# Re-wrapping of long statements in the feed-forward scalar program, the second-attention weight loads and the gate-logit step

A Trainium2 kernel in raw Bass, reviewed for correctness before it was run.

## The reference

~~~python
import numpy as np
import jax
import jax.numpy as jnp
def _softmax(x, axis=-1):
    return jax.nn.softmax(x, axis=axis)
def _gelu(x):
    return jax.nn.gelu(x, approximate=True)
def _silu(x):
    return jax.nn.silu(x)
def _sigmoid(x):
    return jax.nn.sigmoid(x)
def _layernorm(x, axis=-1, eps=1e-05):
    m = jnp.mean(x, axis=axis, keepdims=True)
    v = jnp.var(x, axis=axis, keepdims=True)
    return (x - m) / jnp.sqrt(v + eps)
def _scatter_add(tgt, idx, src, axis=0):
    return tgt.at[idx].add(src)
def _segment_sum(src, seg, n):
    return jax.ops.segment_sum(src, seg, n)
kernel_name = 'mk_sandwich_d2_jaxref_r8_a190e8'
def setup_inputs(seed: int=0):
    np.random.seed(seed)
    _w = jnp.asarray
    def _L0_attn_setup():
        import jax, jax.numpy as jnp
        import numpy as np
        NUM_HEADS = 1
        LN_EPS = 1e-05
        key = jax.random.key(seed)
        ks = jax.random.split(key, 4)
        B, L, D = (8, 512, 128)
        x = jax.random.normal(ks[0], (B, L, D), dtype=jnp.float32)
        qkv_w = jax.random.normal(ks[1], (3 * D, D), dtype=jnp.float32) * np.float32(np.sqrt(1.0 / D))
        qkv_b = jnp.zeros((3 * D,), dtype=jnp.float32)
        proj_w = jax.random.normal(ks[2], (D, D), dtype=jnp.float32) * np.float32(np.sqrt(1.0 / D))
        proj_b = jnp.zeros((D,), dtype=jnp.float32)
        return {'x': x, 'norm_w': jnp.ones((D,), dtype=jnp.float32), 'norm_b': jnp.zeros((D,), dtype=jnp.float32), 'qkv_w': qkv_w, 'qkv_b': qkv_b, 'proj_w': proj_w, 'proj_b': proj_b}
    _L0_attn_in = _L0_attn_setup()
    def _L0_ffn_setup():
        import jax, jax.numpy as jnp
        import numpy as np
        EPS = 1e-08
        def _ternary_linear(x, w):
            alpha = jnp.mean(jnp.abs(w))
            w_t = jnp.sign(w) * (jnp.abs(w) > 0.5 * alpha).astype(w.dtype)
            w_q = w + jax.lax.stop_gradient(w_t - w)
            d = x.shape[-1]
            rms = jnp.sqrt(jnp.sum(x * x, axis=-1, keepdims=True)) / jnp.sqrt(jnp.asarray(d, x.dtype))
            x_norm = x / (rms + EPS)
            return jnp.einsum('bsd,fd->bsf', x_norm, w_q)
        key = jax.random.key(seed)
        k1, k2, k3 = jax.random.split(key, 3)
        d_model, d_ff = (128, 512)
        B, S = (4, 512)
        x = jax.random.normal(k1, (B, S, d_model), dtype=jnp.float32)
        w_up = jax.random.normal(k2, (d_ff, d_model), dtype=jnp.float32) * 0.02
        w_down = jax.random.normal(k3, (d_model, d_ff), dtype=jnp.float32) * 0.02
        return {'x': x, 'w_up': w_up, 'w_down': w_down}
    _L0_ffn_in = _L0_ffn_setup()
    def _L1_attn_setup():
        import jax, jax.numpy as jnp
        import numpy as np
        HIDDEN = 128
        HEADS = 16
        HEAD_DIM = HIDDEN // HEADS
        ROPE_BASE = 10000.0
        def _rope_cos_sin(seq_len, dim):
            inv_freq = 1.0 / ROPE_BASE ** (jnp.arange(0, dim, 2, dtype=jnp.float32) / dim)
            t = jnp.arange(seq_len, dtype=jnp.float32)
            freqs = jnp.einsum('i,j->ij', t, inv_freq)
            emb = jnp.concatenate([freqs, freqs], axis=-1)
            return (jnp.cos(emb), jnp.sin(emb))
        def _apply_rope(x, cos, sin):
            x1, x2 = (x[..., 0::2], x[..., 1::2])
            c = cos[..., :x1.shape[-1]]
            s = sin[..., :x1.shape[-1]]
            return jnp.concatenate([x1 * c - x2 * s, x1 * s + x2 * c], axis=-1)
        key = jax.random.key(seed)
        ks = jax.random.split(key, 9)
        B, S = (4, 256)
        lim = 1.0 / np.sqrt(HIDDEN)
        def lin(kw, kb):
            W = jax.random.uniform(kw, (HIDDEN, HIDDEN), jnp.float32, -lim, lim)
            b = jax.random.uniform(kb, (HIDDEN,), jnp.float32, -lim, lim)
            return (W, b)
        Wq, bq = lin(ks[0], ks[1])
        Wk, bk = lin(ks[2], ks[3])
        Wv, bv = lin(ks[4], ks[5])
        Wo, bo = lin(ks[6], ks[7])
        x = jax.random.normal(ks[8], (B, S, HIDDEN), jnp.float32)
        return {'x': x, 'Wq': Wq, 'bq': bq, 'Wk': Wk, 'bk': bk, 'Wv': Wv, 'bv': bv, 'Wo': Wo, 'bo': bo}
    _L1_attn_in = _L1_attn_setup()
    def _L1_ffn_setup():
        import math
        import jax, jax.numpy as jnp
        import numpy as np
        E = 24
        def layer_norm(x, w, b, eps=1e-06):
            m = x.mean(-1, keepdims=True)
            v = x.var(-1, keepdims=True)
            return (x - m) / jnp.sqrt(v + eps) * w + b
        def top2_dispatch(x, Wg, C):
            logits = x @ Wg
            gates = jax.nn.softmax(logits, axis=-1)
            idx1 = jnp.argmax(gates, axis=-1)
            m1 = jax.nn.one_hot(idx1, E, dtype=x.dtype)
            masked = jnp.where(m1 > 0, -jnp.inf, logits)
            idx2 = jnp.argmax(masked, axis=-1)
            m2 = jax.nn.one_hot(idx2, E, dtype=x.dtype)
            loc1 = jnp.cumsum(m1, axis=0) - m1
            loc2 = jnp.cumsum(m2, axis=0) - m2 + jnp.sum(m1, axis=0, keepdims=True)
            m1 = m1 * (loc1 < C)
            m2 = m2 * (loc2 < C)
            g1 = jnp.sum(gates * m1, axis=-1)
            g2 = jnp.sum(gates * m2, axis=-1)
            denom = jnp.maximum(g1 + g2, 1e-09)
            g1, g2 = (g1 / denom, g2 / denom)
            p1 = jnp.sum(loc1 * m1, axis=-1).astype(jnp.int32)
            p2 = jnp.sum(loc2 * m2, axis=-1).astype(jnp.int32)
            c1 = g1[:, None, None] * m1[:, :, None] * jax.nn.one_hot(p1, C, dtype=x.dtype)[:, None, :]
            c2 = g2[:, None, None] * m2[:, :, None] * jax.nn.one_hot(p2, C, dtype=x.dtype)[:, None, :]
            combine = c1 + c2
            dispatch = (combine > 0).astype(x.dtype)
            return (combine, dispatch)
        def moe_apply(x, combine, dispatch, W, b):
            disp = jnp.einsum('sec,sd->ecd', dispatch, x)
            h = jnp.einsum('ecd,edf->ecf', disp, W) + b[:, None, :]
            return jnp.einsum('sec,ecf->sf', combine, h)
        b, seq, d_in, d_hid = (4, 256, 128, 512)
        ks = jax.random.split(jax.random.key(seed), 6)
        s = 0.02
        return {'x': jax.random.normal(ks[0], (b, seq, d_in), dtype=jnp.float32), 'Wg': jax.random.normal(ks[1], (d_in, E), dtype=jnp.float32) * s, 'W1': jax.random.normal(ks[2], (E, d_in, d_hid), dtype=jnp.float32) * s, 'b1': jnp.zeros((E, d_hid), dtype=jnp.float32), 'W2': jax.random.normal(ks[3], (E, d_hid, d_in), dtype=jnp.float32) * s, 'b2': jnp.zeros((E, d_in), dtype=jnp.float32), 'ln_hid_w': jnp.ones((4, d_hid), dtype=jnp.float32), 'ln_hid_b': jnp.zeros((4, d_hid), dtype=jnp.float32), 'ln_out_w': jnp.ones((d_in,), dtype=jnp.float32), 'ln_out_b': jnp.zeros((d_in,), dtype=jnp.float32)}
    _L1_ffn_in = _L1_ffn_setup()
    _d = {'L0_attn_x': _L0_attn_in['x'], 'L0_attn_norm_w': _L0_attn_in['norm_w'], 'L0_attn_norm_b': _L0_attn_in['norm_b'], 'L0_attn_qkv_w': _L0_attn_in['qkv_w'], 'L0_attn_qkv_b': _L0_attn_in['qkv_b'], 'L0_attn_proj_w': _L0_attn_in['proj_w'], 'L0_attn_proj_b': _L0_attn_in['proj_b'], 'L0_ffn_w_up': _L0_ffn_in['w_up'], 'L0_ffn_w_down': _L0_ffn_in['w_down'], 'L1_attn_Wq': _L1_attn_in['Wq'], 'L1_attn_bq': _L1_attn_in['bq'], 'L1_attn_Wk': _L1_attn_in['Wk'], 'L1_attn_bk': _L1_attn_in['bk'], 'L1_attn_Wv': _L1_attn_in['Wv'], 'L1_attn_bv': _L1_attn_in['bv'], 'L1_attn_Wo': _L1_attn_in['Wo'], 'L1_attn_bo': _L1_attn_in['bo'], 'L1_ffn_Wg': _L1_ffn_in['Wg'], 'L1_ffn_W1': _L1_ffn_in['W1'], 'L1_ffn_b1': _L1_ffn_in['b1'], 'L1_ffn_W2': _L1_ffn_in['W2'], 'L1_ffn_b2': _L1_ffn_in['b2'], 'L1_ffn_ln_hid_w': _L1_ffn_in['ln_hid_w'], 'L1_ffn_ln_hid_b': _L1_ffn_in['ln_hid_b'], 'L1_ffn_ln_out_w': _L1_ffn_in['ln_out_w'], 'L1_ffn_ln_out_b': _L1_ffn_in['ln_out_b']}
    _x0 = _d['L0_attn_x']
    _d['L0_attn_x'] = jax.random.normal(jax.random.fold_in(jax.random.key(seed), 1), (4, 1024, 128), dtype=_x0.dtype)
    del _x0
    return _d
def reference(L0_attn_x, L0_attn_norm_w, L0_attn_norm_b, L0_attn_qkv_w, L0_attn_qkv_b, L0_attn_proj_w, L0_attn_proj_b, L0_ffn_w_up, L0_ffn_w_down, L1_attn_Wq, L1_attn_bq, L1_attn_Wk, L1_attn_bk, L1_attn_Wv, L1_attn_bv, L1_attn_Wo, L1_attn_bo, L1_ffn_Wg, L1_ffn_W1, L1_ffn_b1, L1_ffn_W2, L1_ffn_b2, L1_ffn_ln_hid_w, L1_ffn_ln_hid_b, L1_ffn_ln_out_w, L1_ffn_ln_out_b):
    def _L0_attn_ref(x, norm_w, norm_b, qkv_w, qkv_b, proj_w, proj_b):
        import jax, jax.numpy as jnp
        import numpy as np
        NUM_HEADS = 1
        LN_EPS = 1e-05
        B, L, D = x.shape
        H = NUM_HEADS
        mu = jnp.mean(x, axis=-1, keepdims=True)
        var = jnp.mean(jnp.square(x - mu), axis=-1, keepdims=True)
        h = (x - mu) / jnp.sqrt(var + LN_EPS) * norm_w + norm_b
        qkv = h @ qkv_w.T + qkv_b
        qkv = qkv.reshape(B * H, L // H, 3, D)
        q, k, v = (qkv[..., 0, :], qkv[..., 1, :], qkv[..., 2, :])
        scale = np.float32(1.0 / np.sqrt(L // H))
        w = jax.nn.softmax(jnp.einsum('ncq,nck->nqk', q, k * scale), axis=2)
        a = jnp.einsum('nqk,nck->ncq', w, v)
        a = a.reshape(B, L, D)
        return a @ proj_w.T + proj_b + x
    def _L0_ffn_ref(x, w_up, w_down):
        import jax, jax.numpy as jnp
        import numpy as np
        EPS = 1e-08
        def _ternary_linear(x, w):
            alpha = jnp.mean(jnp.abs(w))
            w_t = jnp.sign(w) * (jnp.abs(w) > 0.5 * alpha).astype(w.dtype)
            w_q = w + jax.lax.stop_gradient(w_t - w)
            d = x.shape[-1]
            rms = jnp.sqrt(jnp.sum(x * x, axis=-1, keepdims=True)) / jnp.sqrt(jnp.asarray(d, x.dtype))
            x_norm = x / (rms + EPS)
            return jnp.einsum('bsd,fd->bsf', x_norm, w_q)
        h = jax.nn.gelu(_ternary_linear(x, w_up), approximate=False)
        return _ternary_linear(h, w_down)
    def _L1_attn_ref(x, Wq, bq, Wk, bk, Wv, bv, Wo, bo):
        import jax, jax.numpy as jnp
        import numpy as np
        HIDDEN = 128
        HEADS = 16
        HEAD_DIM = HIDDEN // HEADS
        ROPE_BASE = 10000.0
        def _rope_cos_sin(seq_len, dim):
            inv_freq = 1.0 / ROPE_BASE ** (jnp.arange(0, dim, 2, dtype=jnp.float32) / dim)
            t = jnp.arange(seq_len, dtype=jnp.float32)
            freqs = jnp.einsum('i,j->ij', t, inv_freq)
            emb = jnp.concatenate([freqs, freqs], axis=-1)
            return (jnp.cos(emb), jnp.sin(emb))
        def _apply_rope(x, cos, sin):
            x1, x2 = (x[..., 0::2], x[..., 1::2])
            c = cos[..., :x1.shape[-1]]
            s = sin[..., :x1.shape[-1]]
            return jnp.concatenate([x1 * c - x2 * s, x1 * s + x2 * c], axis=-1)
        B, S, _ = x.shape
        scale = HEAD_DIM ** (-0.5)
        def proj(W, b):
            y = jnp.einsum('bsd,ed->bse', x, W) + b
            return y.reshape(B, S, HEADS, HEAD_DIM).transpose(0, 2, 1, 3)
        q = proj(Wq, bq)
        k = proj(Wk, bk)
        v = proj(Wv, bv)
        cos, sin = _rope_cos_sin(S, HEAD_DIM)
        cos = cos[None, None]
        sin = sin[None, None]
        q = _apply_rope(q, cos, sin) * scale
        k = _apply_rope(k, cos, sin)
        attn = jnp.einsum('bhsd,bhtd->bhst', q, k)
        attn = jax.nn.softmax(attn, axis=-1)
        out = jnp.einsum('bhst,bhtd->bhsd', attn, v)
        out = out.transpose(0, 2, 1, 3).reshape(B, S, HIDDEN)
        return jnp.einsum('bsd,ed->bse', out, Wo) + bo
    def _L1_ffn_ref(x, Wg, W1, b1, W2, b2, ln_hid_w, ln_hid_b, ln_out_w, ln_out_b):
        import math
        import jax, jax.numpy as jnp
        import numpy as np
        E = 24
        def layer_norm(x, w, b, eps=1e-06):
            m = x.mean(-1, keepdims=True)
            v = x.var(-1, keepdims=True)
            return (x - m) / jnp.sqrt(v + eps) * w + b
        def top2_dispatch(x, Wg, C):
            logits = x @ Wg
            gates = jax.nn.softmax(logits, axis=-1)
            idx1 = jnp.argmax(gates, axis=-1)
            m1 = jax.nn.one_hot(idx1, E, dtype=x.dtype)
            masked = jnp.where(m1 > 0, -jnp.inf, logits)
            idx2 = jnp.argmax(masked, axis=-1)
            m2 = jax.nn.one_hot(idx2, E, dtype=x.dtype)
            loc1 = jnp.cumsum(m1, axis=0) - m1
            loc2 = jnp.cumsum(m2, axis=0) - m2 + jnp.sum(m1, axis=0, keepdims=True)
            m1 = m1 * (loc1 < C)
            m2 = m2 * (loc2 < C)
            g1 = jnp.sum(gates * m1, axis=-1)
            g2 = jnp.sum(gates * m2, axis=-1)
            denom = jnp.maximum(g1 + g2, 1e-09)
            g1, g2 = (g1 / denom, g2 / denom)
            p1 = jnp.sum(loc1 * m1, axis=-1).astype(jnp.int32)
            p2 = jnp.sum(loc2 * m2, axis=-1).astype(jnp.int32)
            c1 = g1[:, None, None] * m1[:, :, None] * jax.nn.one_hot(p1, C, dtype=x.dtype)[:, None, :]
            c2 = g2[:, None, None] * m2[:, :, None] * jax.nn.one_hot(p2, C, dtype=x.dtype)[:, None, :]
            combine = c1 + c2
            dispatch = (combine > 0).astype(x.dtype)
            return (combine, dispatch)
        def moe_apply(x, combine, dispatch, W, b):
            disp = jnp.einsum('sec,sd->ecd', dispatch, x)
            h = jnp.einsum('ecd,edf->ecf', disp, W) + b[:, None, :]
            return jnp.einsum('sec,ecf->sf', combine, h)
        bsz, seq, d = x.shape
        H = 4
        n = seq // H
        S = bsz * n
        C = math.ceil(2 * S / E)
        xg = x.reshape(bsz, H, n, d).transpose(1, 0, 2, 3).reshape(H, S, d)
        def per_group(xf, lw, lb):
            combine, dispatch = top2_dispatch(xf, Wg, C)
            h = moe_apply(xf, combine, dispatch, W1, b1)
            h = layer_norm(h, lw, lb)
            h = jax.nn.relu(h)
            return moe_apply(h, combine, dispatch, W2, b2)
        out = jax.vmap(per_group)(xg, ln_hid_w, ln_hid_b)
        out = out.reshape(H, bsz, n, d).transpose(1, 0, 2, 3).reshape(bsz, seq, d)
        return layer_norm(out + x, ln_out_w, ln_out_b)
    x = L0_attn_x
    x = x + _layernorm(_L0_attn_ref(_layernorm(x, axis=-1), L0_attn_norm_w, L0_attn_norm_b, L0_attn_qkv_w, L0_attn_qkv_b, L0_attn_proj_w, L0_attn_proj_b), axis=-1)
    x = x + _layernorm(_L0_ffn_ref(_layernorm(x, axis=-1), L0_ffn_w_up, L0_ffn_w_down), axis=-1)
    x = x + _layernorm(_L1_attn_ref(_layernorm(x, axis=-1), L1_attn_Wq, L1_attn_bq, L1_attn_Wk, L1_attn_bk, L1_attn_Wv, L1_attn_bv, L1_attn_Wo, L1_attn_bo), axis=-1)
    x = x + _layernorm(_L1_ffn_ref(_layernorm(x, axis=-1), L1_ffn_Wg, L1_ffn_W1, L1_ffn_b1, L1_ffn_W2, L1_ffn_b2, L1_ffn_ln_hid_w, L1_ffn_ln_hid_b, L1_ffn_ln_out_w, L1_ffn_ln_out_b), axis=-1)
    return x
_drawn_inputs = setup_inputs
def setup_inputs(seed=0):
    import zlib
    import numpy as np
    out = dict(_drawn_inputs(seed))
    spreads = {'L0_attn_norm_w': (1.0, 0.2),
     'L0_attn_norm_b': (0.0, 0.1),
     'L0_attn_qkv_b': (0.0, 0.1),
     'L0_attn_proj_b': (0.0, 0.1),
     'L1_ffn_b1': (0.0, 0.1),
     'L1_ffn_b2': (0.0, 0.332),
     'L1_ffn_ln_hid_w': (1.0, 0.6),
     'L1_ffn_ln_hid_b': (0.0, 0.8),
     'L1_ffn_ln_out_w': (1.0, 0.2),
     'L1_ffn_ln_out_b': (0.0, 0.1)}
    factors = {'L1_attn_bq': 8.0, 'L1_attn_bk': 8.0}
    for name, (base, spread) in spreads.items():
        noise = np.random.default_rng([zlib.crc32(name.encode()), seed]).standard_normal(out[name].shape)
        drawn = base * np.exp(spread * noise) if base else spread * noise
        out[name] = jnp.asarray(drawn.astype(out[name].dtype))
    for name, factor in factors.items():
        out[name] = (out[name] * factor).astype(out[name].dtype)
    return out
~~~

## The kernel before

This version passed the check below.

Parts that the change does not touch are left out, as marked.

~~~python
from contextlib import ExitStack
import numpy as np
import concourse.bass as bass
from concourse import mybir
F32 = mybir.dt.float32
BF16 = mybir.dt.bfloat16
I32 = mybir.dt.int32
ALU = mybir.AluOpType
ACT = mybir.ActivationFunctionType
AX = mybir.AxisListType
P = 128
B, L, D = 4, 1024, 128
T = B * L // P
TB = L // P
FF = 512
FC = FF // P
CH = 512
NCH = B * L // CH
EPS = 1e-5
LN_EPS = 1e-6
HEADS, HD = 16, 8
NQ = HEADS // 4
class Chain:
    def __init__(self, engine, sem):
        self.engine, self.sem, self.n = engine, sem, 0
    def mark(self, op):
        op.then_inc(self.sem, 1)
        self.n += 1
# ... lines 29 to 45 left out
def clear_semaphores(pool, R):
    for s in R.pop("used", ()):
        pool.sem_clear(s)
def rsqrt(nc, chain, v, y, t, scale, eps):
    chain.run(nc.vector.tensor_scalar(v, v, scale, eps, ALU.mult, ALU.add))
    chain.run(nc.vector.tensor_scalar(t.bitcast(I32), v.bitcast(I32), 1, None, ALU.logical_shift_right))
# ... lines 52 to 56 left out
def first_attention(nc, R, A):
    with ExitStack() as ctx:
        sb = lambda n, s, d=F32: ctx.enter_context(nc.sbuf_tensor(n, s, d))
        pb = lambda n: ctx.enter_context(nc.psum_tensor(n, [P, 512], F32))
        used = []
        sem = lambda n: used.append(ctx.enter_context(nc.semaphore(n))) or used[-1]
        X, ident, ones = R["X"], R["ident"], R["ones"]
        Y = sb("a_y", [P, T, D])
        Z = sb("a_z", [P, T, D + 4])
        ZT = sb("a_zt", [P, B * L])
# ... lines 67 to 78 left out
        W = sb("a_w", [P, B, P])
# ... lines 80 to 110 left out
        def _(act):
# ... lines 112 to 117 left out
            for b in range(B):
# ... lines 119 to 121 left out
                nc.scalar.activation(r2[:, tb], v128[:, tb], ACT.Sqrt, bias=R["c_eps2"],
                                     scale=(1.0 + EPS) / D).then_inc(std_done, 1)
            for k in range(2 * B):
                act.wait_ge(zt_mm, k + 1)
                nc.scalar.copy(ZT[:, k * CH:(k + 1) * CH], pT[k % 2][:]).then_inc(zt_done, 1)
            for b in range(B):
                act.wait_ge(nm_done, b + 1)
                nc.scalar.activation(W[:, b, :], pW[b][:, 0:P], ACT.Exp, bias=nm[:, b:b + 1],
                                     scale=1.0 / 32.0, accum_out=den[:, b:b + 1]).then_inc(exp_done, 1)
            def std(b):
                tb = slice(b * TB, (b + 1) * TB)
                act.wait_ge(var_done, B + b + 1)
                nc.scalar.activation(r1[:, tb], v128[:, tb], ACT.Sqrt, bias=R["c_eps"],
                                     scale=1.0 / D).then_inc(std_done, 1)
            def normed(b):
                act.wait_ge(nmr_done, b + 1)
# ... lines 138 to 148 left out
        def _(pool):
            nc.gpsimd.memset(R["c_eps"], EPS).then_inc(ones_done, 1)
            nc.gpsimd.memset(R["c_eps2"], EPS * EPS).then_inc(ones_done, 1)
            nc.gpsimd.memset(R["c_ln_eps"], LN_EPS).then_inc(ones_done, 1)
# ... lines 153 to 170 left out
        def _(v):
            c = Chain(v, vs)
            def fold_weights():
# ... lines 174 to 183 left out
                v.wait_ge(folded, 2)
                c.mark(nc.vector.tensor_scalar(bvb[:], ones[:], bvf[:], None, ALU.mult))
            def thresholds():
                v.wait_ge(abs_mm, 1)
                c.mark(nc.vector.tensor_scalar(thr[:, 0:2], pM[:, 0:2], 0.5 / (D * FF), None, ALU.mult))
                c.mark(nc.vector.tensor_scalar(thr[:, 2:4], pM[:, 0:2], -0.5 / (D * FF), None, ALU.mult))
            def ternary():
                for w, out, k in ((up, R["up_t"], 0), (dn, R["down_t"], 1)):
                    c.run(nc.vector.tensor_scalar(pk[:], w[:], thr[:, 2 + k:3 + k], None, ALU.is_lt))
                    c.run(nc.vector.scalar_tensor_tensor(out[:], w[:], thr[:, k:k + 1], pk[:],
                                                         ALU.is_gt, ALU.subtract))
            def stats(b, src):
                tb = slice(b * TB, (b + 1) * TB)
                stats_of(nc, c, src[:, tb, :], st[:, tb, :], TB)
                finish_stats(nc, c, st[:, tb, :], mean[:, tb], v128[:, tb], t1[:, tb],
                             t2[:, tb]).then_inc(var_done, 1)
            def normed(b):
                tb = slice(b * TB, (b + 1) * TB)
                v.wait_ge(std_done, b + 1)
                c.mark(nc.vector.reciprocal(r2[:, tb], r2[:, tb]))
                nc.vector.reciprocal(r1[:, tb], r1[:, tb]).then_inc(r_ready, 1)
                c.wait()
                for t in range(b * TB, (b + 1) * TB):
                    z = nc.vector.tensor_scalar(Z[:, t, 0:D], X[:, t, :], mean[:, t:t + 1], r2[:, t:t + 1],
                                                ALU.subtract, ALU.mult)
                    if t % TB == TB - 1:
                        z.then_inc(z_done, 1)
# ... lines 211 to 218 left out
            def n_copy(b):
# ... lines 220 to 223 left out
                nc.vector.tensor_tensor(Y[:, tb, :], Y[:, tb, :],
                                        pM[:, 2 * P:3 * P].unsqueeze(1).broadcast_to([P, TB, P]),
                                        ALU.add).then_inc(b_read, 1)
            def add_output(b, k):
# ... lines 228 to 254 left out
            nc.vector.tensor_copy(gr[:], pR[0:1, :].rearrange("p (b d) -> p b d", b=B)).then_inc(r_done, 1)
            nc.vector.scalar_tensor_tensor(rr[:], rows2[:, 1:2, :].broadcast_to([1, B, P]), float(L),
                                           pT[1][0:1, :].rearrange("p (b d) -> p b d", b=B),
                                           ALU.mult, ALU.add).then_inc(r_done, 1)
# ... lines 259 to 285 left out
            for t in range(T - TB, T):
                c.mark(nc.vector.tensor_scalar(Y[:, t, :], Y[:, t, :], r1[:, t:t + 1], nmr[:, t:t + 1],
                                               ALU.mult, ALU.add))
            c.wait()
# ... lines 290 to 367 left out
def feed_forward(nc, R, A):
    with ExitStack() as ctx:
        sb = lambda n, s, d=F32: ctx.enter_context(nc.sbuf_tensor(n, s, d))
        pb = lambda n: ctx.enter_context(nc.psum_tensor(n, [P, 512], F32))
        used = []
        sem = lambda n: used.append(ctx.enter_context(nc.semaphore(n))) or used[-1]
        X, ident, ones = R["X"], R["ident"], R["ones"]
        Z = sb("f_z", [P, T, D])
        ZT = sb("f_zt", [P, B * L])
        H = sb("f_h", [P, 2, FC, CH])
        SQ = sb("f_sq", [P, 3, FC, CH])
        O = sb("f_o", [P, T, D])
        st = sb("f_st", [P, T, 6])
        mean, v128, r1, r2, t1, t2, ssq, mean2, q1, q2, nmr = (sb(f"f_s{i}", [P, T]) for i in range(11))
        PARTS = (slice(0, 3 * TB), slice(3 * TB, T))
        pT = [pb("f_pt0"), pb("f_pt1")]
        pU = [pb("f_pu0"), pb("f_pu1")]
        pD = [pb("f_pd0"), pb("f_pd1")]
        pQ = [pb("f_pq0"), pb("f_pq1")]
        var_done, std_done, z_done, zt_mm, zt_done = (sem(n) for n in (
            "var_done", "std_done", "z_done", "zt_mm", "zt_done"))
        up_mm, h_done, sq_done, down_mm, o_read = (sem(n) for n in (
            "up_mm", "h_done", "sq_done", "down_mm", "o_read"))
        s_done, rms_done, u_done = sem("s_done"), sem("rms_done"), sem("u_done")
        sqs_done, sum_mm, q_read, scale_done, u2_done = (sem(n) for n in (
            "sqs_done", "sum_mm", "q_read", "scale_done", "u2_done"))
        vs, ps = sem("f_vec"), sem("f_pool")
        block = ctx.enter_context(nc.Block())
        @block.scalar
        def _(act):
            def std(b):
                tb = slice(b * TB, (b + 1) * TB)
                act.wait_ge(var_done, b + 1)
                nc.scalar.activation(r1[:, tb], v128[:, tb], ACT.Sqrt, bias=R["c_eps"], scale=1.0 / D)
                nc.scalar.activation(r2[:, tb], v128[:, tb], ACT.Sqrt, scale=1.0 / D).then_inc(std_done, 1)
            def zt(k):
                act.wait_ge(zt_mm, k + 1)
                nc.scalar.copy(ZT[:, k * CH:(k + 1) * CH], pT[k % 2][:]).then_inc(zt_done, 1)
            def deviations(part, ts):
                act.wait_ge(s_done, 2 * part + 1)
                nc.scalar.activation(q1[:, ts], ssq[:, ts], ACT.Sqrt, scale=1.0 / FF).then_inc(rms_done, 1)
                act.wait_ge(s_done, 2 * part + 2)
                nc.scalar.activation(q2[:, ts], v128[:, ts], ACT.Sqrt, bias=R["c_eps"], scale=1.0 / D).then_inc(rms_done, 1)
            std(0)
            zt(0)
            for b in range(1, B):
                std(b)
            for k in range(NCH):
                if k + 1 < NCH:
                    zt(k + 1)
                if k == NCH - 1:
                    deviations(0, PARTS[0])
                if k >= 2:
                    act.wait_ge(down_mm, k - 1)
                    act.wait_ge(sq_done, FC * (k - 1))
                for f in range(FC):
                    act.wait_ge(up_mm, FC * k + f + 1)
                    nc.scalar.activation(H[:, k % 2, f, :], pU[f % 2][:], ACT.Gelu).then_inc(h_done, 1)
            act.wait_ge(scale_done, 1)
            for t in range(2 * TB):
                u = nc.scalar.activation(Z[:, t, :], O[:, t, :], ACT.Identity, bias=nmr[:, t:t + 1],
                                         scale=q1[:, t:t + 1])
                if t % TB == TB - 1:
                    u.then_inc(u_done, 1)
            deviations(1, PARTS[1])
        @block.gpsimd
        def _(pool):
            clear_semaphores(pool, R)
            for k in range(NCH):
                pool.wait_ge(sq_done, FC * (k + 1))
                nc.gpsimd.tensor_tensor(SQ[:, k % 3, 0:2, :], SQ[:, k % 3, 0:2, :], SQ[:, k % 3, 2:4, :], ALU.add
                                        ).then_inc(ps, 1)
                pool.wait_ge(ps, k + 1)
                nc.gpsimd.tensor_tensor(SQ[:, k % 3, 0, :], SQ[:, k % 3, 0, :], SQ[:, k % 3, 1, :], ALU.add
                                        ).then_inc(sqs_done, 1)
            pool.wait_ge(u2_done, 1)
# ... lines 444 to 451 left out
        def _(v):
            c = Chain(v, vs)
            def stats(b):
                tb = slice(b * TB, (b + 1) * TB)
                stats_of(nc, c, X[:, tb, :], st[:, tb, :], TB)
                finish_stats(nc, c, st[:, tb, :], mean[:, tb], v128[:, tb], t1[:, tb],
                             t2[:, tb]).then_inc(var_done, 1)
            def normed(b):
# ... lines 460 to 466 left out
                for t in range(b * TB, (b + 1) * TB):
                    z = nc.vector.tensor_scalar(Z[:, t, :], X[:, t, :], mean[:, t:t + 1], r1[:, t:t + 1],
                                                ALU.subtract, ALU.mult)
                    if t % TB == TB - 1:
                        z.then_inc(z_done, 1)
# ... lines 472 to 478 left out
            def outputs(k):
                ts = slice(4 * k, 4 * k + 4)
                v.wait_ge(down_mm, k + 1)
                nc.vector.tensor_copy(O[:, ts, :], pD[k % 2][:].rearrange("p (t d) -> p t d", t=4)).then_inc(o_read, 1)
                v.wait_ge(sum_mm, k + 1)
                nc.vector.tensor_copy(ssq[:, ts], pQ[k % 2][:, 0:4]).then_inc(q_read, 1)
                v.wait_ge(o_read, k + 1)
                for t in range(4 * k, 4 * k + 4):
                    c.mark(nc.vector.bn_stats(st[:, t, :], O[:, t, :]))
            def scales(part, ts):
                c.wait()
                v.wait_ge(q_read, (NCH - 2, NCH)[part])
                finish_stats(nc, c, st[:, ts], mean2[:, ts], v128[:, ts], t1[:, ts], t2[:, ts]).then_inc(s_done, 1)
                v.wait_ge(rms_done, 2 * part + 1)
                c.run(nc.vector.tensor_scalar(q1[:, ts], q1[:, ts], 1e-8, None, ALU.add))
                c.run(nc.vector.reciprocal(q1[:, ts], q1[:, ts]))
                c.run(nc.vector.tensor_tensor(t1[:, ts], q1[:, ts], q1[:, ts], ALU.mult))
                v.wait_ge(s_done, 2 * part + 1)
                nc.vector.tensor_tensor(v128[:, ts], v128[:, ts], t1[:, ts], ALU.mult).then_inc(s_done, 1)
                v.wait_ge(rms_done, 2 * part + 2)
                c.run(nc.vector.reciprocal(q2[:, ts], q2[:, ts]))
                c.run(nc.vector.tensor_tensor(q1[:, ts], q1[:, ts], q2[:, ts], ALU.mult))
                nc.vector.scalar_tensor_tensor(nmr[:, ts], mean2[:, ts], -1.0, q1[:, ts], ALU.mult,
                                               ALU.mult).then_inc(scale_done, 1)
            def output_normed(b):
                for t in range(b * TB, (b + 1) * TB):
                    u = nc.vector.tensor_scalar(Z[:, t, :], O[:, t, :], mean2[:, t:t + 1], q1[:, t:t + 1],
                                                ALU.subtract, ALU.mult)
                return u
            stats(0)
# ... lines 509 to 576 left out
SCALE = float(HD) ** -0.5
MAX_SHIFT = 20.0
SPLIT_Q = (0, 0, 0, 1, 1, 2)
SPLIT_K = (0, 1, 2, 0, 1, 0)
RUNS = ((0, 3), (3, 2), (5, 1))
ROW_SHIFT = 8 * len(SPLIT_Q)
UNITS = B * NQ
def second_projections(nc, R, A, S):
    with ExitStack() as ctx:
        sb = lambda n, s, d=F32: ctx.enter_context(nc.sbuf_tensor(n, s, d))
        pb = lambda n: ctx.enter_context(nc.psum_tensor(n, [P, 512], F32))
        used = []
        sem = lambda n: used.append(ctx.enter_context(nc.semaphore(n))) or used[-1]
        X, ident = R["X"], R["ident"]
        Z = sb("b_z", [P, T, D])
        ZT = sb("b_zt", [P, B * L])
# ... lines 593 to 607 left out
        st = sb("b_st", [P, T, 6])
        mean, v128, r1, t1, t2 = (sb(f"b_s{i}", [P, T]) for i in range(5))
        pT = [pb("b_pt0"), pb("b_pt1")]
        pA = [pb("b_pa0"), pb("b_pa1")]
# ... lines 612 to 672 left out
        def _(act):
            def std(b):
                tb = slice(b * TB, (b + 1) * TB)
                act.wait_ge(var_done, b + 1)
                nc.scalar.activation(r1[:, tb], v128[:, tb], ACT.Sqrt, bias=R["c_eps"],
                                     scale=1.0 / D).then_inc(std_done, 1)
            def zt(k):
                act.wait_ge(zt_mm, k + 1)
                nc.scalar.copy(ZT[:, k * CH:(k + 1) * CH], pT[k % 2][:]).then_inc(zt_done, 1)
            def shift(b):
                act.wait_ge(m2_done, b + 1)
                nc.scalar.activation(m2[:], m2[:], ACT.Sqrt).then_inc(m_done, 1)
            def norms(i):
                k, w = i // 2, i % 2
# ... lines 687 to 718 left out
        def _(pool):
# ... lines 720 to 723 left out
            def last_part(i):
                pool.wait_ge(mid_done, i + 1)
                nc.gpsimd.tensor_tensor(part(i, 2), r[:, i % 2, :], part(i, 1),
                                        ALU.subtract).then_inc(lo_done, 1)
            for i in range(2 * NCH):
                pool.wait_ge(ab_read, 2 * i + 2)
# ... lines 730 to 738 left out
        def _(v):
# ... lines 740 to 764 left out
            def value(k):
                v.wait_ge(v_mm, k + 1)
                nc.vector.tensor_tensor(
                    R["V"][:, (k // 2) * NQ:(k // 2 + 1) * NQ, 4 * (k % 2):4 * (k % 2) + 4, :],
                    pV[:].rearrange("p (t n e) -> p n t e", t=4, n=NQ),
                    bv[:].rearrange("p (n e) -> p n e", n=NQ).unsqueeze(2).broadcast_to([P, NQ, 4, 32]),
                    ALU.add).then_inc(v_read, 1)
            def remainder(i):
# ... lines 773 to 776 left out
                nc.vector.tensor_tensor(r[:, i % 2, :], q[:, i % 2, :], part(i, 0),
                                        ALU.subtract).then_inc(r_done, 1)
            def bounds(b):
                tb = slice(b * L, (b + 1) * L)
# ... lines 781 to 785 left out
            def shifts(b):
                v.wait_ge(m_done, b + 1)
                c.mark(nc.vector.tensor_reduce(mmax[:, b:b + 1], m2[:], AX.X, ALU.max))
                nc.vector.tensor_scalar(sh[:, b, :], m2[:], -1.0, None, ALU.mult).then_inc(sh_done, 1)
            stats(0)
# ... lines 791 to 860 left out
def exact_maxima(nc, R, S):
    with ExitStack() as ctx:
        sb = lambda n, s, d=F32: ctx.enter_context(nc.sbuf_tensor(n, s, d))
        sem = lambda n: ctx.enter_context(nc.semaphore(n))
        Q, K = sb("m_q", [P, 2, L], BF16), sb("m_k", [P, 2, L], BF16)
# ... lines 866 to 868 left out
        pS = [ctx.enter_context(nc.psum_tensor(f"m_ps{i}", [P, 1024], F32)) for i in range(2)]
        pT = ctx.enter_context(nc.psum_tensor("m_pt", [P, 1024], F32))
# ... lines 871 to 873 left out
        NS = TB * 4
# ... lines 875 to 891 left out
        def _(v):
            slow = v.value_load(R["flag"], min_val=0, max_val=1)
            with v.If(slow > 0):
                with v.Fori(0, UNITS) as n:
# ... lines 896 to 903 left out
                    v.wait_ge(vs, n * 5 + 2)
                    nc.vector.tensor_tensor(rest[:], neg[:], parts[:, 0, :], ALU.subtract).then_inc(vs, 1)
                    v.wait_ge(vs, n * 5 + 3)
                    nc.vector.tensor_copy(parts[:, 1, :], rest[:]).then_inc(vs, 1)
                    v.wait_ge(vs, n * 5 + 4)
                    nc.vector.tensor_tensor(rest[:], rest[:], parts[:, 1, :], ALU.subtract).then_inc(vs, 1)
                    v.wait_ge(vs, n * 5 + 5)
                    nc.vector.tensor_copy(parts[:, 2, :], rest[:]).then_inc(parts_done, 1)
# ... lines 912 to 933 left out
LATE = ((6, 0, -1), (9, 1, 0), (16, 0, 1), (17, 1, 0), (46, 1, 4), (48, 0, 5), (56, 1, 6))
NX = len(LATE)
LATE_BEFORE = {0: 1, 1: 4, 5: 5, 6: 6}
def second_scores(nc, R, A, S):
    with ExitStack() as ctx:
        sb = lambda n, s, d=F32: ctx.enter_context(nc.sbuf_tensor(n, s, d))
        sem = lambda n: ctx.enter_context(nc.semaphore(n))
        Q = [sb(f"s_q{i}", [P, 2, L], BF16) for i in range(2)]
        K = [sb(f"s_k{i}", [P, 2, L], BF16) for i in range(2)]
        V4 = [sb(f"s_v{i}", [P, TB, 4, 32]) for i in range(2)]
        E = [sb(f"s_e{i}", [P, 4, CH]) for i in range(4)]
        AS = [sb(f"s_as{i}", [P, CH]) for i in range(2)]
        rec = sb("s_rec", [P, 4, 4])
        O = sb("s_o", [P, TB, D])
        OT = YT = sb("s_ot", [P, 2, CH])
        SO = YB = sb("s_so", [P, TB, D])
        wo, bo, wg = sb("s_wo", [P, P]), sb("s_bo", [P, P]), sb("s_wg", [P, NE])
        LG = sb("s_lg", [P, TB, NE])
        st = sb("s_st", [P, TB, 6])
        mean, v128, r1, t1, t2 = (sb(f"s_s{i}", [P, TB]) for i in range(5))
        zero = sb("s_zero", [P, ROWS])
        pS = [ctx.enter_context(nc.psum_tensor(f"s_ps{i}", [P, 1024], F32)) for i in range(2)]
        acc = [ctx.enter_context(nc.psum_tensor(f"s_acc{i}", [P, CH], F32)) for i in range(2)]
        pX = [ctx.enter_context(nc.psum_tensor(f"s_px{i}", [P, CH], F32)) for i in range(2)]
        qk_in = [sem(f"qk_in{i}") for i in range(2)]
        scores, exp_done, av_done, v_staged, acc_read, tr_mm, o_done, rec_done = (sem("s_" + n) for n in (
            "scores", "exp_done", "av_done", "v_staged", "acc_read", "tr_mm", "o_done", "rec_done"))
        v_zero, w_in, late_mm, late_read, yb_done, yn_done = (sem("s_" + n) for n in (
            "v_zero", "w_in", "late_mm", "late_read", "yb_done", "yn_done"))
        var_done, std_done, vs = sem("s_var_done"), sem("s_std_done"), sem("s_vec")
        X, top, ix = R["X"], sb("s_top", [P, TB, 8]), sb("s_ix", [P, TB, 8], mybir.dt.uint32)
        block = ctx.enter_context(nc.Block())
        STEPS = 2 * TB
        G = NQ * STEPS
        HU = 2 * NQ
        def over_batches(engine, batch):
            batch(0, True)
            with engine.Fori(1, B) as b:
                batch(b, False)
        @block.sync
        def _(sp):
            def load(b, c):
                for sb_, s in ((Q, "q"), (K, "k")):
                    sp.dma_start(sb_[c % 2][:], S[s][b, :, c, :, :]).then_inc(qk_in[c % 2], 16)
            for n in range(UNITS):
                if n >= 2:
                    sp.wait_ge(scores, 2 * STEPS * (n - 1))
                load(n // NQ, n % NQ)
                if n == 1:
                    sp.dma_start(wo[:], A["wo_t"]).then_inc(w_in, 16)
                    sp.dma_start(bo[:], A["bo"].partition_broadcast(P)).then_inc(w_in, 16)
                    sp.dma_start(wg[:], A["w_gate"]).then_inc(w_in, 16)
                    sp.dma_start(R["W1"][:], A["w1"].rearrange("e d f -> d e f")).then_inc(R["w_in"], 16)
                    sp.dma_start(R["W2"][:].rearrange("p e c d -> p (e c) d"), A["w2"].rearrange("e (c p) d -> p (e c) d", p=P)
                                 ).then_inc(R["w_in"], 16)
                    sp.wait_ge(v_zero, 5)
                    for h in range(GR):
                        for e in range(0, NE, 6):
                            sp.dma_start(R["x_rows"][h][e:e + 6].rearrange("e r d -> (e r d)").rearrange(
                                "(p k q) -> p k q", p=P, q=ROWS), zero[:].unsqueeze(1).broadcast_to([P, 6, ROWS])
                                ).then_inc(R["zero_out"], 16)
        @block.scalar
        def _(act):
            def batch(b, first):
                for g in range(G):
                    for pair in range(2):
                        act.wait_ge(scores, b * (2 * G) + (2 * g + pair + 1))
                        if pair == 0 and (g >= 4 or not first):
                            act.wait_ge(av_done, b * G + (g - 3))
                        nc.scalar.activation(E[g % 4][:, 2 * pair:2 * pair + 2, :],
                                             pS[pair][:].rearrange("p (a s) -> p a s", a=2),
                                             ACT.Exp, scale=SCALE).then_inc(exp_done, 1)
            over_batches(act, batch)
            for n in range(2):
                act.wait_ge(var_done, n + 1)
                nc.scalar.activation(r1[:], v128[:], ACT.Sqrt, bias=R["c_eps"], scale=1.0 / D).then_inc(std_done, 1)
        @block.gpsimd
        def _(pool):
            for i in range(2):
                nc.gpsimd.memset(V4[i][:], 0.0).then_inc(v_zero, 1)
            nc.gpsimd.memset(zero[:], 0.0).then_inc(v_zero, 1)
            pool.wait_ge(v_zero, 3)
            for i in range(2):
                nc.gpsimd.memset(V4[i][:, :, :, HD:HD + 1], 1.0).then_inc(v_zero, 1)
            for b in range(B):
                pool.wait_ge(yb_done, b + 1)
                pool.wait_ge(v_staged, NQ * (b + 1))
                nc.gpsimd.tensor_copy(R["Yn"][:, b * TB:(b + 1) * TB, :], YB[:]).then_inc(yn_done, 1)
        @block.vector
        def _(v):
# ... lines 1024 to 1028 left out
            c = Chain(v, vs)
            tiles = lambda ap, p: ap[:, p * TB:(p + 1) * TB, :]
            def late(p, i):
                v.wait_ge(late_mm, p * NX + (i + 1))
# ... lines 1033 to 1035 left out
                if i in (2, 3):
                    op = nc.vector.tensor_tensor(SO[:, 4 * i - 8:4 * i - 4, :], bank.rearrange("p (t d) -> p t d", t=4),
                                                 bo[:].unsqueeze(1).broadcast_to([P, 4, D]), ALU.add)
                if i in (4, 5):
                    op = nc.vector.tensor_copy(YT[:, i - 4, :], bank)
                if i == 6:
                    op = nc.vector.tensor_copy(LG[:], bank[:, 0:TB * NE].rearrange("p (t e) -> p t e", t=TB))
                op.then_inc(late_read, 1)
            def statistics(p, src):
                chained = [nc.vector.bn_stats(st[:, t, :], src(t)) for t in range(TB)]
                for op in chained:
                    c.mark(op)
                c.wait()
                last = finish_stats(nc, c, st[:], mean[:], v128[:], t1[:], t2[:])
                if p < B - 1:
                    c.run(last)
                else:
                    last.then_inc(var_done, 1)
            def output_statistics(p):
                v.wait_ge(late_read, p * NX + 4)
                statistics(p, lambda t: SO[:, t, :])
            def inverse_deviation():
                rsqrt(nc, c, v128[:], r1[:], t1[:], 1.0 / D, EPS)
            def inverse_from_scalar(n):
                v.wait_ge(std_done, n)
                c.run(nc.vector.reciprocal(r1[:], r1[:]))
            def output_normed(p):
                for t in range(TB):
                    c.mark(nc.vector.tensor_scalar(SO[:, t, :], SO[:, t, :], mean[:, t:t + 1], r1[:, t:t + 1],
                                                   ALU.subtract, ALU.mult))
                c.wait()
            def residual(p):
                c.run(nc.vector.tensor_tensor(tiles(X[:], p), tiles(X[:], p), SO[:], ALU.add))
                statistics(p, lambda t: X[:, p * TB + t, :])
            def normed(p):
                for t in range(TB):
                    y = nc.vector.tensor_scalar(YB[:, t, :], X[:, p * TB + t, :],
                                                mean[:, t:t + 1], r1[:, t:t + 1], ALU.subtract, ALU.mult)
                    if t == TB - 1:
                        y.then_inc(yb_done, 1)
            def largest(p):
                v.wait_ge(late_read, p * NX + NX)
                v.wait_ge(yn_done, p + 1)
                for t in range(TB):
                    c.mark(nc.vector.max(top[:, t, :], LG[:, t, :]))
                c.wait()
            def choices(p):
                for t in range(TB):
                    c.mark(nc.vector.max_index(ix[:, t, :], top[:, t, :], LG[:, t, :]))
                c.mark(nc.vector.tensor_tensor(tiles(R["EX"], p)[:, :, 0:NE], LG[:], top[:, :, 0:1].broadcast_to([P, TB, NE]),
                                               ALU.subtract))
                c.mark(nc.vector.tensor_tensor(tiles(R["EX"], p)[:, :, NE:NE + 1], top[:, :, 1:2], top[:, :, 0:1],
                                               ALU.subtract))
                c.wait()
                c.run(nc.vector.tensor_copy(tiles(R["eidx"], p), ix[:, :, 0:2]))
            def batch(b, first, last):
                p = b - 1
                if not first:
                    late(p, 0)
                for hu in range(HU):
                    v.wait_ge(av_done, b * G + TB * (hu + 1))
                    nc.vector.tensor_copy(AS[hu % 2][:], acc[hu % 2][:]).then_inc(acc_read, 1)
                    if hu % 2 == 1 and not (last and hu // 2 + 2 >= NQ):
                        stage(b * NQ + (hu // 2 + 2), hu // 2)
                    if not first:
                        if hu == 0:
                            late(p, 1)
                        if hu == 1:
                            late(p, 2)
                            late(p, 3)
                            output_statistics(p)
                        if hu == 2:
                            output_normed(p)
                        if hu == 3:
                            inverse_deviation()
                        if hu == 5:
                            late(p, 5)
                        if hu == 6:
                            late(p, 6)
                        if hu == 7:
                            choices(p)
                    v.wait_ge(tr_mm, b * HU + (hu + 1))
                    o = pX[hu % 2][:].rearrange("p (t h e) -> p t h e", t=4, h=4)
                    nc.vector.reciprocal(rec[:], o[:, :, :, HD]).then_inc(rec_done, 1)
# ... lines 1120 to 1122 left out
                    nc.vector.tensor_tensor(O[:, t0:t0 + 4, col:col + 32].rearrange("p t (h e) -> p t h e", h=4),
                                            o[:, :, :, 0:HD], rec[:].unsqueeze(3).broadcast_to([P, 4, 4, HD]),
                                            ALU.mult).then_inc(o_done, 1)
                    if not first:
# ... lines 1127 to 1231 left out
NHS = 3
GR = 4
GT = T // GR
NE = 24
CAP = -(-2 * GT * P // NE)
ROWS = 96
EB = 4
NB = NE // EB
BIG = 100000.0
# ... lines 1241 to 1250 left out
def routing(nc, R, A):
    with ExitStack() as ctx:
        sb = lambda n, s, d=F32: ctx.enter_context(nc.sbuf_tensor(n, s, d))
        pb = lambda n: ctx.enter_context(nc.psum_tensor(n, [P, 512], F32))
        sem = lambda n: ctx.enter_context(nc.semaphore(n))
        EX, eidx = R["EX"], R["eidx"]
        iota_i, iota = sb("r_iota_i", [P, NE], I32), sb("r_iota", [P, NE])
        M = sb("r_m", [P, T, 2, NE], BF16)
        PF = sb("r_pf", [P, GR, GT + 1, 2 * NE], BF16)
        before, onesb = sb("r_before", [P, P], BF16), sb("r_onesb", [P, P], BF16)
        LP = sb("r_lp", [P, T, 2, NE])
# ... lines 1262 to 1281 left out
        def _(act):
            nc.scalar.activation(EX, EX, ACT.Exp).then_inc(ex_done, 1)
        @block.vector
        def _(v):
            c = Chain(v, vs)
            v.wait_ge(consts, 2)
            for k in range(2):
                c.mark(nc.vector.tensor_tensor(M[:, :, k, :], iota[:].unsqueeze(1).broadcast_to([P, T, NE]),
                                               eidx[:, :, k:k + 1].broadcast_to([P, T, NE]), ALU.is_equal))
            c.wait()
            Mt = M[:].rearrange("p (b h r) k e -> p b h r (k e)", b=B, h=GR)
# ... lines 1293 to 1305 left out
            c.run(nc.vector.tensor_reduce(p2[:], LP[:], AX.X, ALU.add))
            c.mark(nc.vector.tensor_scalar(valid[:], p2[:], CAP - 0.5, None, ALU.is_lt))
            c.run(nc.vector.tensor_scalar(p2[:], p2[:], float(CAP), None, ALU.min))
            c.run(nc.vector.scalar_tensor_tensor(sl[:], eidx, float(ROWS), p2[:], ALU.mult, ALU.add))
            c.mark(nc.vector.tensor_copy(R["take"], sl[:]))
            c.run(nc.vector.tensor_scalar(s2[:], valid[:], -BIG, BIG, ALU.mult, ALU.add))
            nc.vector.tensor_tensor(R["send"], sl[:], s2[:], ALU.add).then_inc(send_done, 1)
# ... lines 1313 to 1337 left out
def expert_layers(nc, R, A, DR):
    with ExitStack() as ctx:
        sb = lambda n, s, d=F32: ctx.enter_context(nc.sbuf_tensor(n, s, d))
        pb = lambda n: ctx.enter_context(nc.psum_tensor(n, [P, 512], F32))
        sem = lambda n: ctx.enter_context(nc.semaphore(n))
        X, Yn, ident, W1, W2, GD = R["X"], R["Yn"], R["ident"], R["W1"], R["W2"], R["GD"]
        gate, take, send = R["gate"], R["take"], R["send"]
        XS = [sb(f"e_xs{i}", [ROWS, EB, D]) for i in range(3)]
        XT = [sb(f"e_xt{i}", [P, EB * ROWS]) for i in range(2)]
        HS = [sb(f"e_hs{i}", [ROWS, FF]) for i in range(NHS)]
        HL = [sb(f"e_hl{i}", [ROWS, 2, FF]) for i in range(3)]
        GA = [[sb(f"e_g{k}{i}", [P, FF]) for k in range(2)] for i in range(2)]
        TT = sb("e_t", [P, GT, FF])
        HT = [sb(f"e_ht{c}", [P, EB * ROWS]) for c in range(FC)]
        YS = [sb(f"e_ys{i}", [ROWS, EB, D]) for i in range(2)]
        YA = [[sb(f"e_ya{k}{i}", [P, D]) for k in range(2)] for i in range(2)]
        GTT = sb("e_gt", [NE, GT * P])
# ... lines 1355 to 1377 left out
        XD, HD_, YD = DR["x"], DR["h"], DR["y"]
        ORDER = [("u", 0), ("b", 0), ("u", 1), ("b", 1), ("w", 0), ("u", 2), ("b", 2), ("w", 1), ("u", 3), ("b", 3),
# ... lines 1380 to 1555 left out
        def _(act):
# ... lines 1557 to 1602 left out
            for n, eps in enumerate((R["c_ln_eps"], R["c_eps"])):
                act.wait_ge(var_done, n + 1)
                nc.scalar.activation(r1[:], v128[:], ACT.Sqrt, bias=eps, scale=1.0 / D).then_inc(std_done, 1)
        @block.vector
        def _(v):
            c = Chain(v, vs)
            group = lambda ap, h: ap.rearrange("p (b h r) d -> p b h r d", b=B, h=GR)[:, :, h, :, :]
            def combine(h):
# ... lines 1611 to 1629 left out
                for i in range(GT):
                    nc.vector.tensor_scalar(TT[:, i, :], TT[:, i, :], mean[:, i:i + 1], r1[:, i:i + 1],
                                            ALU.subtract, ALU.mult).then_inc(n_done, 1)
            def normalise(h, eps):
                for i in range(GT):
# ... lines 1635 to 1671 left out
def experts(nc, R, A, out):
    with ExitStack() as ctx:
        sb = lambda n, s, d=F32: ctx.enter_context(nc.sbuf_tensor(n, s, d))
        R["sent"] = [ctx.enter_context(nc.semaphore(f"sent{h}")) for h in range(GR)]
# ... lines 1676 to 1678 left out
        DR = {"x": R["x_rows"], "out": out,
              "h": [nc.dram_tensor(f"h_rows{h}", (NE, ROWS, FF), F32, kind="Internal").ap() for h in range(GR)],
              "y": [nc.dram_tensor(f"y_rows{h}", (NE, ROWS, D), F32, kind="Internal").ap() for h in range(GR)]}
        routing(nc, R, A)
        expert_layers(nc, R, A, DR)
def build(nc, A, out):
    with ExitStack() as ctx:
        sb = lambda n, s, d=F32: ctx.enter_context(nc.sbuf_tensor(n, s, d))
        consts = sb("consts", [P, 8])
        R = {
# ... lines 1689 to 1691 left out
        with nc.sbuf_tensor("up_t", [P, FF], F32) as R["up_t"], nc.sbuf_tensor("down_t", [P, FF], F32) as R["down_t"]:
# ... lines 1693 to 1697 left out
        S = {n: nc.dram_tensor(f"stack_{n}", (B, P, NQ, 2, L), BF16, kind="Internal").ap() for n in "qk"}
        second_projections(nc, R, A, S)
        exact_maxima(nc, R, S)
        R["w_in"], R["zero_out"] = (ctx.enter_context(nc.semaphore(n)) for n in ("experts_in", "zero_out"))
        R["W1"], R["W2"] = sb("w_1", [P, NE, FF]), sb("w_2", [P, NE, FC, D])
        R["x_rows"] = [nc.dram_tensor(f"x_rows{h}", (NE, ROWS, D), F32, kind="Internal").ap() for h in range(GR)]
# ... lines 1704 to 1747 left out
def kernel(**inputs):
# ... lines 1749 to 1752 left out
    A = {k: nc.dram_tensor(f"in_{k}", z.shape, mybir.dt.from_np(z.dtype), kind="ExternalInput").ap()
         for k, z in arrays.items()}
    out = nc.dram_tensor("out_x", (B * L, D), F32, kind="ExternalOutput").ap()
# ... lines 1756 to 1759 left out
~~~

## The change

The edit tidies the source by breaking three over-long statements at other argument boundaries. They are the square root that yields the output deviations in `feed_forward`, the load of the second expert weights in `second_scores`, and the subtraction of the top gate logit in `choices`. Operands, scales, semaphores and increments are meant to stay as they were, so the emitted instruction streams should be identical.

~~~diff
--- before.py
+++ after.py
@@ -406,9 +406,10 @@
             def deviations(part, ts):
                 act.wait_ge(s_done, 2 * part + 1)
                 nc.scalar.activation(q1[:, ts], ssq[:, ts], ACT.Sqrt, scale=1.0 / FF).then_inc(rms_done, 1)
                 act.wait_ge(s_done, 2 * part + 2)
-                nc.scalar.activation(q2[:, ts], v128[:, ts], ACT.Sqrt, bias=R["c_eps"], scale=1.0 / D).then_inc(rms_done, 1)
+                nc.scalar.activation(q2[:, ts], v128[:, ts], ACT.Sqrt, bias=R["c_eps"],
+                                     scale=1.0 / D).then_inc(rms_done, 1)
             std(0)
             zt(0)
             for b in range(1, B):
                 std(b)
@@ -983,10 +984,10 @@
                     sp.dma_start(wo[:], A["wo_t"]).then_inc(w_in, 16)
                     sp.dma_start(bo[:], A["bo"].partition_broadcast(P)).then_inc(w_in, 16)
                     sp.dma_start(wg[:], A["w_gate"]).then_inc(w_in, 16)
                     sp.dma_start(R["W1"][:], A["w1"].rearrange("e d f -> d e f")).then_inc(R["w_in"], 16)
-                    sp.dma_start(R["W2"][:].rearrange("p e c d -> p (e c) d"), A["w2"].rearrange("e (c p) d -> p (e c) d", p=P)
-                                 ).then_inc(R["w_in"], 16)
+                    sp.dma_start(R["W2"][:].rearrange("p e c d -> p (e c) d"),
+                                 A["w2"].rearrange("e (c p) d -> p (e c) d", p=P)).then_inc(R["w_in"], 16)
                     sp.wait_ge(v_zero, 5)
                     for h in range(GR):
                         for e in range(0, NE, 6):
                             sp.dma_start(R["x_rows"][h][e:e + 6].rearrange("e r d -> (e r d)").rearrange(
@@ -1081,10 +1082,10 @@
                 c.wait()
             def choices(p):
                 for t in range(TB):
                     c.mark(nc.vector.max_index(ix[:, t, :], top[:, t, :], LG[:, t, :]))
-                c.mark(nc.vector.tensor_tensor(tiles(R["EX"], p)[:, :, 0:NE], LG[:], top[:, :, 0:1].broadcast_to([P, TB, NE]),
-                                               ALU.subtract))
+                c.mark(nc.vector.tensor_tensor(tiles(R["EX"], p)[:, :, 0:NE], LG[:],
+                                               top[:, :, 0:1].broadcast_to([P, TB, NE]), ALU.subtract))
                 c.mark(nc.vector.tensor_tensor(tiles(R["EX"], p)[:, :, NE:NE + 1], top[:, :, 1:2], top[:, :, 0:1],
                                                ALU.subtract))
                 c.wait()
                 c.run(nc.vector.tensor_copy(tiles(R["eidx"], p), ix[:, :, 0:2]))
~~~

## The check

The check is the build for the chip, then a run in the instruction-level simulator with its race detector on. The run must end, and the outputs must be finite and agree with the reference within bounds. The ways it can end:

A. it passes
B. a data race: two accesses to the same memory (SBUF, PSUM or DRAM) that nothing orders, a PSUM bank conflict among them
C. a semaphore race: a wait that different increments can meet, or an increment or clear that is not ordered with a wait and can change what the wait sees
D. deadlock or hang: instructions wait on each other for ever, whether the build finds the cycle, the simulator stops, or the run times out
E. NaN or inf turns up in an output or on the way
F. wrong values: finite, but they differ from the reference by more than the check allows
G. a read of memory that was never written or still holds another tile's data, or an access out of bounds
H. the build refuses the kernel: no space, an operand or instruction that the hardware rules do not allow, or a check of the builder such as low-precision accumulation
I. the chip stops the program with an error

## The review, before the run

The earlier version passed, so the question is whether any of the three edited statements now builds a different instruction, increments a different semaphore, or changes the order of instructions.

**`deviations` in `feed_forward`.** Both versions call `nc.scalar.activation(q2[:, ts], v128[:, ts], ACT.Sqrt, bias=R["c_eps"], scale=1.0 / D).then_inc(rms_done, 1)`. The break falls after the comma that follows `bias=R["c_eps"],`, inside the open parenthesis. The closing parenthesis after `1.0 / D` still ends `activation`, so `then_inc` still binds to the instruction.
- `rms_done` rises by 2 per part, and `scales` waits for `2 * part + 1` and `2 * part + 2`: 1 and 2, then 3 and 4. This holds.
- `s_done` rises by 2 per part, from `finish_stats(...)` and from the `v128` product. ScalarE waits for 1, 2, 3 and 4. This holds.
- `deviations(0, PARTS[0])` still runs at `k == NCH - 1`. Part 0 is 24 tiles, six chunks of four, which matches `q_read` at `NCH - 2` = 6. VectorE needs nothing from chunk 7 to get there, so no new cycle appears.
- `v128` is multiplied in place before the second wait on `s_done` and read by ScalarE after it. That order is unchanged.

**The W2 load in `second_scores`.** The new text ends `p=P)).then_inc(R["w_in"], 16)`. The first parenthesis closes `rearrange` and the second closes `sp.dma_start`. The increment therefore stays on the DMA, not on an access pattern.
- Destination `"p e c d -> p (e c) d"` gives [128, 96, 128]. Source `"e (c p) d -> p (e c) d"` with `p=P` gives 128 × (24·4) × 128. The shapes agree, and neither string changed.
- `R["w_in"]` still receives 16 from W1 and 16 from W2, 32 in all. The local `w_in` still receives 48 from `wo`, `bo` and `wg`. The two names were not swapped.
- The statement is still inside `if n == 1:` and still before `sp.wait_ge(v_zero, 5)`. GpSimd makes 2 + 1 + 2 = 5 increments without waiting on these DMAs.
- The zeroing loop is untouched: 4 groups × 4 DMAs × 16 = 256 on `zero_out`.

**`choices`.** The operands remain `tiles(R["EX"], p)[:, :, 0:NE]`, `LG[:]`, `top[:, :, 0:1].broadcast_to([P, TB, NE])` and `ALU.subtract`, in that order. The sign of the logit difference is therefore kept.
- The two closing parentheses after `ALU.subtract` end `tensor_tensor` and `c.mark`, so the `Chain` counter still advances once for this operation. A lost mark would leave this write out of the count that the following `c.wait()` rests on; none is lost.
- The two `EX` writes cover columns 0–23 and column 24, which are disjoint. `c.wait()` still precedes the copy of `ix` into `eidx`.
- `LG` and `top` are written in `late(p, 6)` and `largest(p)`, neither of which is edited.

**Everything else.** The diff adds, removes or moves no buffer, PSUM bank, semaphore, wait, loop bound or dtype. Slots and banks are laid out as before, there is no new uninitialised read, and the numerics are bit for bit the same. Indentation of continuation lines has no meaning inside parentheses, and the statement indentation is kept, so no statement leaves its branch or loop. Buffers are named explicitly (`f_s{i}`, `s_so`) in the visible code, so moved line numbers do not affect allocation there.

The place that deserves the least trust is the W2 load, because it is the only edit that moves a closing parenthesis between lines. Counted out, it is balanced and binds as before.

Chances: A 97%, B 0.5%, C 0.5%, D 0.4%, E 0.2%, F 0.6%, G 0.2%, H 0.5%, I 0.1%.

Forecast: A.

## The result

The version passed the check.

## Which parts matter

Each of these was run through the same check:

- the change without its part at lines 410 to 410 (from `nc.scalar.activation(q2[:, ts], v128[:, ts], ACT.Sqrt, bias=R["c_eps"]`) of the kernel before: passed the check
- the change without its part at lines 987 to 988 (from `sp.dma_start(R["W2"][:].rearrange("p e c d -> p (e c) d"), A["w2"].rea`) of the kernel before: passed the check
- the change without its part at lines 1085 to 1086 (from `c.mark(nc.vector.tensor_tensor(tiles(R["EX"], p)[:, :, 0:NE], LG[:], t`) of the kernel before: passed the check

## Why

The change alters no Python expression. It breaks three statements at other points inside open parentheses, where line ends and indentation carry no meaning. The version before passed, the full change passed, and the change without any one of its three parts passed. No part repairs another or depends on another.

**The square root in `deviations`.** The break follows `bias=R["c_eps"],`, and the next line is `scale=1.0 / D).then_inc(rms_done, 1)`. The closing parenthesis still ends `activation`, so the increment stays on the instruction that writes `q2`.
- VectorE orders its use of `q2` by `v.wait_ge(rms_done, 2 * part + 2)`. Each part gives `rms_done` two increments, so the waits for 1, 2, 3 and 4 are met.
- Suppose the edit had dropped this `then_inc`. In part 0, `rms_done` would stop at 1. ScalarE could get no further than `act.wait_ge(scale_done, 1)`, which in its program comes before `deviations(1, PARTS[1])`. VectorE would stand in `scales(0, ...)` at the wait for 2, before the instruction that increments `scale_done`. ScalarE could not pass the wait for VectorE's `scale_done`, and VectorE would wait for an increment that ScalarE does not make before that wait. Not run.

**The W2 load.** The new line ends `p=P)).then_inc(R["w_in"], 16)`. The first parenthesis closes `rearrange` and the second closes `sp.dma_start`, so the increment is still attached to the DMA.
- Both rearrange strings are unchanged. They give 128 × 96 × 128 on each side, from 24 experts × 4 chunks.
- `R["w_in"]` still gets 16 from W1 and 16 from W2. The local `w_in` still gets 48 from `wo`, `bo` and `wg`.
- The near names are the hazard here. Writing `w_in` in place of `R["w_in"]` would, from the loads shown, leave 16 on the experts' semaphore and put 64 on the local one. A wait for 32 on the experts' semaphore would then not be met by these loads, and a wait on the local semaphore could be met by the wrong DMA. The waits lie in parts left out. Not run.

**The subtraction in `choices`.** The operands keep their order: `LG[:]`, then `top[:, :, 0:1].broadcast_to([P, TB, NE])`, then `ALU.subtract`.
- Exchanging the two inputs would flip the sign of columns 0 to 23 of what `routing` later passes to `ACT.Exp`. What that does to the gates depends on lines left out. Not run.
- The two parentheses after `ALU.subtract` close `tensor_tensor` and `c.mark`, so the chain still counts this instruction once.
- Losing the `c.mark` would leave the write out of the count that the following `c.wait()` rests on. Not run.
- The next instruction writes column 24 of `EX`, apart from columns 0 to 23 written here. The copy of `ix` into `eidx` still follows `c.wait()`.

All three statements also keep their place: `deviations` is called where it was, the load is still under `if n == 1:`, and the subtraction still follows the `max_index` loop. Buffers, banks and waits are not named in the changed lines of the diff except inside these unchanged expressions.

**What the evidence does not settle.** The runs show that each form passes. They do not compare the emitted instructions. That these are identical follows from reading the expressions. The safety of the surrounding schedule rests on the earlier pass, since much of it is left out above.

## On a chip

Nothing shown was run on a chip, so a simulator pass leaves the chip's behaviour open for this version exactly as for the one before, since by reading the code both build the same instructions. One point a chip run would test is the ordering inside `choices`. The Trainium skill's page "VectorE: DVE Perf Modes" says that consecutive VectorE instructions do not make a read-after-write safe without a semaphore, and here that ordering rests on `c.wait()`.

## The review in hindsight

The forecast was right. The deciding step was matching each closing parenthesis to its call, then checking that `then_inc` and `c.mark` still take the same instruction. With operands and semaphore names compared as well, that left no reason to expect another result from an edit that only moves line breaks.

Two statements went further than the text allows. The review calls the W2 load "the only edit that moves a closing parenthesis between lines". That is wrong: the edit in `deviations` moves `).then_inc(rms_done, 1)` down a line, and the edit in `choices` moves `top[:, :, 0:1].broadcast_to([P, TB, NE])`, with its closing parenthesis, down one. The W2 load is still a fair choice for least trust, but for another reason: `w_in` and `R["w_in"]` stand side by side in that branch.

The review also says "VectorE needs nothing from chunk 7 to get there". The wait `v.wait_ge(q_read, (NCH - 2, NCH)[part])` fits that, but the place where `scales` is called is in lines left out. The pass of the version before was the sounder ground, and the edit does not touch that order.

## What to carry to other kernels

When a change only re-wraps statements, match every closing parenthesis to its call and check that each semaphore increment and chain mark still belongs to the same instruction. Then compare operand order, and semaphore names that differ by little, such as `w_in` and `R["w_in"]`. Check also that no statement leaves its branch or loop. Where all of these agree, reading gives no reason to expect another result than that of the version before; here the whole change and the change without each part passed the check, as that version had.
